# A change to a kernel

A Trainium2 kernel in raw Bass. Each change is traced through the code before it is run; then its result is given, and at the end why.

## The inputs

The reference program's inputs, by name, type and shape:

~~~text
L0_attn_inp: float32 [1, 1024, 256]
L0_attn_rms_w: float32 [256]
L0_attn_w_qkv: float32 [256, 6144]
L0_attn_k_pos: float32 [32, 64, 64]
L0_attn_v_pos: float32 [32, 64, 64]
L0_attn_kc_w: float32 [32, 64, 64, 64]
L0_attn_kc_b: float32 [32, 64]
L0_attn_vc_w: float32 [32, 64, 64, 64]
L0_attn_vc_b: float32 [32, 64]
L0_attn_mem_kv: float32 [2, 32, 4, 64]
L0_attn_w_comb: float32 [256, 96]
L0_attn_b_comb: float32 [96]
L0_attn_w_out: float32 [2048, 256]
L0_ffn_w1: float32 [1024, 256]
L0_ffn_b1: float32 [1024]
L0_ffn_w2: float32 [256, 1024]
L0_ffn_b2: float32 [256]
~~~

## The kernel

This version passes the check below. Parts that the changes do not touch are left out, as marked.

~~~python
from contextlib import ExitStack
import concourse.bass as bass
from concourse import mybir
F32 = mybir.dt.float32
F32R = mybir.dt.float32r
ALU = mybir.AluOpType
ACT = mybir.ActivationFunctionType
AX = mybir.AxisListType
P = 128
S, DIM, H, DH = 1024, 256, 32, 64
W = 128
CBS = 64
NB = S // CBS
T = S // P
KT = DIM // P
NP = H // 2
DFF = 1024
FT = DFF // P
SCALE = DH ** -0.5
NEG = -1e30
LN_EPS, RMS_EPS, Q_EPS = 1e-5, 1.1920929e-07, 1e-8
WARM = 18
ROUND = 1.5 * 2 ** 23
PRO_ITEMS = ([f"{n}{j}" for n in ("xr", "pos") for j in range(4)] + ["k0", "k1", "v0", "v1"]
             + [f"xn{j}" for j in range(4)] + ["q0", "q1", "t0", "t1", "g0", "g1"]
             + [f"{n}{j}" for n in ("w1", "w2") for j in range(4)])
FFN_ITEMS = [f"h{g}_{f}" for g in range(2) for f in range(FT)]
FFN_OUT = [f"f{g}_{j}" for g in range(2) for j in range(2)]
ORDER = PRO_ITEMS + [x for g in range(2) for x in FFN_ITEMS[g * FT:(g + 1) * FT] + FFN_OUT[g * 2:g * 2 + 2]]
RING0 = len(ORDER)
PAIR_ITEMS = ["k0", "k1", "v0", "v1", "q0", "q1", "c0", "c1", "t0", "t1"]
RING_PER_PAIR = len(PAIR_ITEMS)
assert RING0 % 2 == 0 and all(int(x[-1]) % 2 == n % 2 for n, x in enumerate(ORDER))
def layer(nc, inp, rms_w, w_qkv, k_pos, v_pos, kc_w, kc_b, vc_w, vc_b, w_comb, b_comb, w_out,
          w1, b1, w2, b2, out):
    with ExitStack() as ctx:
        def sb(name, shape, dtype=F32, at=ctx):
            return at.enter_context(nc.sbuf_tensor(name, shape, dtype))
        def sem(name):
            return ctx.enter_context(nc.semaphore(name))
        acc = sb("acc", [P, T, DIM])
        xr_h = sb("xr_h", [P, KT, S], F32R)
        xr_l = sb("xr_l", [P, KT, S], F32R)
        pw_h = sb("pw_h", [P, KT, 3, P], F32R)
        pw_l = sb("pw_l", [P, KT, 3, P], F32R)
        pos_T = sb("pos_T", [P, NP, 2, CBS])
        with ExitStack() as early:
            raw = sb("raw", [P, 8192], at=early)
        with ExitStack() as early:
            g_h = sb("g_h", [P, FT, 512], F32R, at=early)
            g_l = sb("g_l", [P, FT, 512], F32R, at=early)
        conv_w = [sb(f"conv_w{s}", [P, 2, DH, CBS]) for s in (1, 0)][::-1]
        proj_w = [sb(f"proj_w{s}", [P, KT, 3, P]) for s in range(2)]
        out_w = [sb(f"out_w{s}", [P, DIM]) for s in range(2)]
        conv_b = [sb(f"conv_b{s}", [P, P]) for s in range(2)]
        with ExitStack() as early:
            xn_h = sb("xn_h", [P, KT, S], F32R, at=early)
            xn_l = sb("xn_l", [P, KT, S], F32R, at=early)
        kqv1 = sb("kqv1", [P, 4, S])
        kz = [[sb(f"kz{s}{h}", [P, S]) for h in range(2)] for s in range(1)]
        kz.append([kqv1[:, 0], kqv1[:, 1]])
        q_T = [sb("q_T0", [P, S]), kqv1[:, 2]]
        v_T = sb("v_T", [P, S])
        v_tok = [sb("v_tok0", [P, T, P]), kqv1[:, 3].rearrange("p (t n) -> p t n", t=T)]
        kvb = sb("kvb", [P, CBS, 64])
        s_neg = sb("s_neg", [P, 2, 2, 2 * W])
        with ExitStack() as early:
            xr_xn = sb("xr_xn", [P, T, DIM], at=early)
            xr_T = sb("xr_T", [P, KT, S], at=early)
        with ExitStack() as early:
            w1_T = sb("w1_T", [P, KT, DFF], F32R, at=early)
            w2_T = sb("w2_T", [P, FT, DIM], F32R, at=early)
        prob = sb("prob", [P, 4, 2, 2 * W])
        turned_o = sb("turned_o", [P, 2, 2, 4 * P])
        prob_T = turned_o[:, 0].rearrange("p a (c n) -> p a c n", c=4)
        o_T = turned_o[:, 1]
        ncol = sb("ncol", [P, T, 2])
        lsum = sb("lsum", [P, T, 2])
        rinv = sb("rinv", [P, T, 2])
        rloc = sb("rloc", [P, T, 2])
        gate_p = sb("gate_p", [P, 2, T, 2])
        gate = sb("gate", [P, NP, 2, T, 2])
        c_s = sb("c_s", [P, T, 2, NB])
        c_e = sb("c_e", [P, T, 2, NB])
        c_f = sb("c_f", [P, T, 2 * NB])
        c_p = sb("c_p", [P, T, 3, 2 * NB], F32R)
        c_m = sb("c_m", [P, T * 2])
        c_l = sb("c_l", [P, T * 2])
        c_r = sb("c_r", [P, T * 2])
        c_g = sb("c_g", [P, T * 2])
        pc_T = sb("pc_T", [P, S], F32R)
# ... lines 92 to 103 left out
        rms_c = sb("rms_c", [P, KT])
        b1_c = sb("b1_c", [P, FT])
        b2_r = sb("b2_r", [P, DIM])
        bc_r = sb("bc_r", [P, 3 * H])
# ... lines 108 to 112 left out
        xr = xc = xr_xn
        w1_s = raw[:, 0:2048].rearrange("p (j c) -> p j c", j=FT)
        w2_s = raw[:, 2048:4096].rearrange("p (j f) -> p j f", j=2)
        pos_raw = raw[:, 4096:6144].rearrange("p (h d) -> p h d", h=H)
# ... lines 117 to 120 left out
        bank = [ctx.enter_context(nc.psum_tensor(f"bank{n}", [P, 512], F32)) for n in range(8)]
# ... lines 122 to 140 left out
        emptied = [sem(f"ring_emptied{n}") for n in range(2)]
# ... lines 142 to 149 left out
        sim_done, sim_read, exp_done = sem("sim_done"), sem("sim_read"), sem("exp_done")
# ... lines 151 to 154 left out
        FREE_SIM, FREE_EXP, FREE_PT, FREE_PV, FREE_Y, FREE_BANK = 2, 4, 4, 2, 3, 1
        def wait_filled(eng, k):
            eng.wait_ge(filled[k % 2], k // 2 + 1)
        def pro(name):
            return ORDER.index(name)
        class Pair:
            def __init__(self, i, s):
                self.i, self.s, self.p = i, s, i * 2 + s
                self.nxt = None if s == -1 else (1 - s)
                self.nxt_use = i + s
            def ordinal_last(self, name):
                return self.p * (RING_PER_PAIR // 2) + (RING0 // 2 + 1)
            def ordinal(self, name):
                return self.p * (RING_PER_PAIR // 2) + (RING0 // 2 + PAIR_ITEMS.index(name) // 2 + 1)
        def ring_wait_free(pe, b, ordinal):
            pe.wait_ge(emptied[b], ordinal - 1)
        block = ctx.enter_context(nc.Block())
        @block.sync
        def _(sp):
            def load_proj(q, s):
                for kt in range(KT):
                    sp.dma_start(proj_w[s][:, kt], w_qkv[kt * P:(kt + 1) * P].rearrange("c (j n) -> c j n", j=3)[:, :, bass.ds(q * P, P)]).then_inc(proj_in[s], 16)
            def load_conv(q, s):
                for kv, src in enumerate((kc_w, vc_w)):
                    for h in range(2):
                        sp.dma_start(conv_w[s][64 * h:64 * h + 64, kv],
                                     src[bass.ds(q * 2 + h, 1)].rearrange("a o i t -> (a i) o t")).then_inc(conv_in[s], 16)
            def load_bias(q, s):
                for kv, src in enumerate((kc_b, vc_b)):
                    for h in range(2):
                        r = 32 * kv + 16 * h
                        sp.dma_start(conv_b[s][r:r + 16, 64 * kv:64 * kv + 64],
                                     src[bass.ds(q * 2 + h, 1)].broadcast_to([16, DH])).then_inc(bias_in[s], 16)
            def load_outw(q, s):
                sp.dma_start(out_w[s][:], w_out[bass.ds(q * P, P)]).then_inc(outw_in[s], 16)
# ... lines 190 to 207 left out
            load_outw(1, 1)
            sp.wait_ge(filled[1], pro("f1_1") // 2 + 1)
            load_conv(1, 1)
            def pair(i, s):
                p = i * 2 + s
                sp.wait_ge(filled[1], p * (RING_PER_PAIR // 2) + (RING0 // 2 - 2))
                load_proj(p + 2, s)
                sp.wait_ge(conv_evac, p + 1)
                load_conv(p + 2, s)
                load_bias(p + 2, s)
                sp.wait_ge(y_done, p * 4 + (FREE_Y + 4))
                load_outw(p + 2, s)
# ... lines 220 to 228 left out
        def _(pool):
            n = [0]
            def link(ins):
                n[0] += 1
                ins.then_inc(pch, 1)
                pool.wait_ge(pch, n[0])
# ... lines 235 to 243 left out
            def split_weights(slot, use, q):
                split_high(slot, use, 0)
                split_high(slot, use, 1)
                split_low(slot, q, 0)
                split_low(slot, q, 1)
            def split_high(slot, use, kt):
                if kt == 0:
                    pool.wait_ge(proj_in[slot], (use + 1) * 32)
                    pool.sem_inc(split_begun, 1)
                pool.tensor_copy(out=pw_h[:, kt], in_=proj_w[slot][:, kt]).then_inc(w_split, 1)
            def split_low(slot, q, kt):
                pool.wait_ge(w_split, q * 4 + (kt + 2))
                pool.tensor_tensor(out=pw_l[:, kt], in0=proj_w[slot][:, kt], in1=pw_h[:, kt], op=ALU.subtract).then_inc(w_split, 1)
                if kt == KT - 1:
                    pool.wait_ge(w_split, q * 4 + 4)
# ... lines 259 to 290 left out
            def build(q, slot, kv):
                for h in range(2):
                    r = slice(64 * h, 64 * h + 64)
                    src = (kz[slot][h] if kv == 0 else v_T)[r, 0:512].rearrange("p (n t) -> p t n", t=CBS)
                    pos = pos_T[r, bass.ds(q, 1), kv].rearrange("p a t -> p (a t)").unsqueeze(2).broadcast_to([64, CBS, NB // 2])
                    c = 32 * kv + 16 * h
                    pool.tensor_tensor(out=kvb[r, :, c:c + NB // 2], in0=src, in1=pos, op=ALU.add).then_inc(bd_ready, 1)
                    pool.wait_ge(bd_ready, q * 4 + (2 * kv + h + 1))
            pool.wait_ge(emptied[0], pro("v0") // 2 + 1)
            pool.wait_ge(emptied[1], pro("pos3") // 2 + 1)
            build(0, 0, 0)
            build(0, 0, 1)
# ... lines 303 to 307 left out
            pool.wait_ge(b2_added, 4)
            pool.wait_ge(filled[1], pro("q1") // 2 + 1)
            split_weights(1, 0, 1)
            for b in range(2):
                pool.wait_ge(filled[b], pro(f"h1_{FT - 2 + b}") // 2 + 1)
            link(pool.memset(kz[1][0][64:128], 0.0))
            link(pool.memset(kz[1][1][0:64], 0.0))
            pool.sem_inc(consts, 1)
            def pair(i, s, prep, split):
                pr = Pair(i, s)
                def scale(b):
                    lo = 0 if b else W
                    pool.wait_ge(r_ready, pr.p * T + (b + 1))
                    pool.tensor_tensor(out=prob[:, b % 4, :, lo:], in0=prob[:, b % 4, :, lo:],
                                       in1=rloc[:, b].unsqueeze(2).broadcast_to([P, 2, 2 * W - lo]), op=ALU.mult).then_inc(p_ready, 1)
                scale(0)
                if prep:
                    pool.wait_ge(conv_done, pr.p + 1)
                    pool.wait_ge(emptied[0], pr.ordinal("k0"))
                    build(pr.p + 1, pr.nxt, 0)
                    pool.wait_ge(emptied[0], pr.ordinal("v0"))
                    build(pr.p + 1, pr.nxt, 1)
                for b in range(1, T):
                    scale(b)
                    if split and b == 2:
                        pool.wait_ge(filled[1], pr.ordinal("q1"))
                    if split and b in (2, 3):
                        split_high(s, i + 1, b - 2)
                    if split and b in (4, 5):
                        split_low(s, pr.p + 2, b - 4)
            with pool.Fori(0, NP // 2 - 1) as i:
                pair(i, 0, True, True)
                pair(i, 1, True, True)
            pair(NP // 2 - 1, 0, True, False)
            pair(NP // 2 - 1, 1, False, False)
        @block.tensor
        def _(pe):
            cnt = [0]
            def item_pro(name, fn):
                k = pro(name)
                if k >= 2:
                    pe.wait_ge(emptied[k % 2], k // 2)
                fn(ring[k % 2]).then_inc(filled[k % 2], 1)
            def tr4(blocks, idn=None):
                def f(ps):
                    for j, a in enumerate(blocks):
                        w = a.shape[0]
                        last = pe.transpose(ps[:, j * w:(j + 1) * w], a, ident[0:w, 0:w])
                    return last
                return f
            def project(j, half):
                def f(ps):
                    parts = [(w, x, kt) for kt in range(KT) for w, x in ((pw_h, xr_h), (pw_l, xr_h), (pw_h, xr_l))]
                    for n, (w, x, kt) in enumerate(parts):
                        last = pe.matmul(ps[:], w[:, kt, j, :], x[:, kt, half * 512:half * 512 + 512],
                                         start=(n == 0), stop=(n == len(parts) - 1))
                    return last
                return f
            def v_back(half):
                return tr4([v_T[:, (4 * half + j) * P:(4 * half + j + 1) * P] for j in range(4)])
            def conv(slot, t0, t1):
                for t in range(t0, t1):
                    g = 64 * (t % 2)
                    last = pe.matmul(p_conv[g:g + 64, 0:128], kvb[:, t, :],
                                     conv_w[slot][:, :, :, t].rearrange("p a o -> p (a o)"),
                                     start=(t < 2), stop=(t >= CBS - 2), skip_group_check=True)
                return last
            pe.wait_ge(consts, 2)
            for _ in range(WARM):
                pe.matmul(p_y[:, 0:P], ident[:], ident[:], start=True, stop=True)
            for kt in range(KT):
                for half in range(2):
                    if kt == 0:
                        pe.wait_ge(xr_ready, 4 * half + 4)
                    item_pro(f"xr{2 * kt + half}", tr4([xr[:, 4 * half + j, kt * P:kt * P + P] for j in range(4)]))
            pe.wait_ge(pos_in, 32)
            for m in range(4):
                item_pro(f"pos{m}", tr4([pos_raw[:, 8 * m + 2 * j:8 * m + 2 * j + 2, :].rearrange("p h d -> p (h d)") for j in range(4)]))
            pe.wait_ge(x_split, 4)
            pe.wait_ge(w_split, 4)
            for half in range(2):
                item_pro(f"k{half}", project(1, half))
            for half in range(2):
                item_pro(f"v{half}", project(2, half))
            pe.wait_ge(wsum, 2)
            pe.matmul(p_y[:, 0:2], ones[:], wstat[:, 0:2], start=True, stop=True).then_inc(wtot, 1)
            pe.wait_ge(xn_ready, T)
            for kt in range(KT):
                for half in range(2):
                    item_pro(f"xn{2 * kt + half}", tr4([xc[:, 4 * half + j, kt * P:kt * P + P] for j in range(4)]))
            for half in range(2):
                item_pro(f"q{half}", project(0, half))
            for half in range(2):
                item_pro(f"t{half}", v_back(half))
            pe.wait_ge(small_in, 64)
            for g in range(2):
                def f(ps, g=g):
                    for j in range(4):
                        for kt in range(KT):
                            last = pe.matmul(ps[:, j * 96:(j + 1) * 96], xr_T[:, kt, (4 * g + j) * P:(4 * g + j + 1) * P],
                                             wcomb[:, kt], start=(kt == 0), stop=(kt == KT - 1))
                    return last
                item_pro(f"g{g}", f)
            pe.wait_ge(wq_ready, 1)
            for kt in range(KT):
                for half in range(2):
                    item_pro(f"w1{2 * kt + half}", tr4([w1_s[:, 4 * half + j, kt * P:kt * P + P] for j in range(4)]))
            pe.wait_ge(wq_ready, 2)
            for m in range(4):
                item_pro(f"w2{m}", tr4([w2_s[:, e, (2 * m + f) * P:(2 * m + f + 1) * P] for f in range(2) for e in range(2)]))
            for g in range(2):
                for b in range(2):
                    pe.wait_ge(emptied[b], pro(f"w2{2 + b}") // 2 + 1)
                for ft in range(FT):
                    def f(ps, g=g, ft=ft):
                        for kt in range(KT):
                            for x in (xn_h, xn_l):
                                last = pe.matmul(ps[:], w1_T[:, kt, ft * P:(ft + 1) * P], x[:, kt, g * 512:g * 512 + 512],
                                                 start=(kt == 0 and x is xn_h), stop=(kt == KT - 1 and x is xn_l))
                        return last
                    item_pro(f"h{g}_{ft}", f)
                for j in range(2):
                    def f(ps, g=g, j=j):
                        for m in range(2):
                            for ft in range(FT):
                                if j == m == 0:
                                    pe.wait_ge(g_split, FT * g + ft + 1)
                                for x in (g_h, g_l):
                                    last = pe.matmul(ps[:, m * DIM:(m + 1) * DIM], x[:, ft, (2 * j + m) * P:(2 * j + m + 1) * P],
                                                     w2_T[:, ft], start=(ft == 0 and x is g_h), stop=(ft == FT - 1 and x is g_l))
                        return last
                    item_pro(f"f{g}_{j}", f)
            pe.wait_ge(bd_ready, 4)
            pe.wait_ge(bd2_ready, 4)
            pe.wait_ge(conv_in[0], 64)
            conv(0, 0, CBS).then_inc(conv_done, 1)
            def sim(p, s, b):
                if b == 1:
                    pe.wait_ge(y_added, p * 4 + FREE_BANK)
                pe.wait_ge(sim_read, p * T + (b + 1))
                lo = (b - 1) * W if b else 0
                for h in range(2):
                    last = pe.matmul(p_sim[b % 2][:, h * 256 + (0 if b else W):(h + 1) * 256], q_T[s][:, b * P:(b + 1) * P],
                                     kz[s][h][:, lo:(b + 1) * W], start=True, stop=True)
                last.then_inc(sim_done, 1)
            def pair(i, s, prep):
                pr = Pair(i, s)
                p, nx = pr.p, pr.nxt
                def item(name, fn):
                    b = int(name[1])
                    ring_wait_free(pe, b, pr.ordinal(name) if prep else pr.ordinal_last(name))
                    fn(ring[b]).then_inc(filled[b], 1)
                def turn_probs(b):
                    pe.wait_ge(p_ready, p * T + (b + 1))
                    pe.wait_ge(pt_evac, p * T + (b + FREE_BANK))
                    for h in range(2):
                        for c in range(0 if b else 1, 2):
                            last = pe.transpose(p_pt[:, (2 * h + c) * P:(2 * h + c + 1) * P],
                                                prob[:, b % 4, h, c * W:(c + 1) * W], ident[:])
                    last.then_inc(pt_done, 1)
                def pv(b):
                    pe.wait_ge(pt_evac, p * T + (b + 1 + FREE_BANK))
                    for c in range(0 if b else 1, 2):
                        for h in range(2):
                            last = pe.matmul(p_o[64 * h:64 * h + 64, (b % 4) * P:(b % 4 + 1) * P],
                                             v_tok[s][:, b - 1 + c, 64 * h:64 * h + 64], prob_T[:, b % 2, 2 * h + c, :],
                                             start=False, stop=True, skip_group_check=True)
                    last.then_inc(pv_done, 1)
                def comp_out(half):
                    pe.wait_ge(emptied[half], pr.ordinal(f"c{half}") if prep else pr.ordinal_last(f"c{half}"))
                    pe.wait_ge(o_evac, p * 2 + (half + FREE_BANK))
                    pe.matmul(p_o[:], cv_bd[:], pc_T[:, half * 512:half * 512 + 512], start=True, stop=False,
                              skip_group_check=True)
                def y(j):
                    half = j // 2
                    if j % 2 == 0:
                        pe.wait_ge(o_evac, p * 2 + (half + 1 + FREE_BANK))
                        pe.wait_ge(outw_in[s], (i + 1) * 16)
                    bank_y = p_y
                    if j < 3:
                        pe.wait_ge(y_added, p * 4 + (j + FREE_BANK))
                    else:
                        pe.wait_ge(sim_read, p * T + (T + FREE_SIM))
                        bank_y = p_sim[1]
                    for m in range(2):
                        c = (2 * (j % 2) + m) * P
                        last = pe.matmul(bank_y[:, m * DIM:(m + 1) * DIM], o_T[:, half, c:c + P], out_w[s][:], start=True, stop=True)
                    last.then_inc(y_done, 1)
                pe.wait_ge(conv_evac, p + 1)
                for h in range(2):
                    pe.matmul(ck_ps[64 * h:64 * h + 64, 16 * h:16 * h + 16], conv_s[:, 0:64], sel[:, 16 * h:16 * h + 16],
                              start=True, stop=True, skip_group_check=True)
                pe.matmul(cv_ps, sel_v[:].rearrange("p a b -> p (a b)"), conv_s[:, 64:128], start=True, stop=True,
                          skip_group_check=True).then_inc(sel_done, 1)
                if prep:
                    pe.wait_ge(w_split, p * 4 + 8)
                    item("k0", project(1, 0))
                    item("k1", project(1, 1))
                pe.wait_ge(ckcv, p + 1)
                pe.wait_ge(pt_evac, p * T + FREE_BANK)
                for g in range(4):
                    last = pe.matmul(p_pt[32 * g:32 * g + 32, 0:256], ck_bd[:], q_T[s][:, g * 256:(g + 1) * 256],
                                     start=True, stop=True, skip_group_check=True)
                last.then_inc(csT_done, 1)
                sim(p, s, 1)
                pe.wait_ge(csT_evac, p + 1)
                for j in range(2):
                    last = pe.transpose(p_conv[:, 256 + j * P:256 + (j + 1) * P], cs_T[:, j * P:(j + 1) * P], ident[:])
                last.then_inc(csim_done, 1)
                if prep:
                    item("v0", project(2, 0))
                    item("v1", project(2, 1))
                if prep:
                    item("q0", project(0, 0))
                    item("q1", project(0, 1))
                turn_probs(0)
                pe.wait_ge(pc_ready, p + 1)
                for half in range(2):
                    def f(ps, half=half):
                        for j in range(4):
                            last = pe.transpose(ps[0:96, j * P:(j + 1) * P],
                                                c_p[:, 4 * half + j].rearrange("p a n -> p (a n)").bitcast(F32), ident[:])
                        return last
                    item(f"c{half}", f)
                sim(p, s, 2)
                comp_out(0)
                for b in range(T):
                    if b:
                        turn_probs(b)
                        if b + 2 < T:
                            sim(p, s, b + 2)
                    if prep:
                        if b == 0:
                            for half in range(2):
                                pe.wait_ge(emptied[half], pr.ordinal(f"v{half}"))
                                item(f"t{half}", v_back(half))
                        else:
                            if b == 1:
                                pe.wait_ge(bd_ready, p * 4 + 8)
                                pe.wait_ge(bd2_ready, p * 4 + 8)
                                pe.wait_ge(conv_in[nx], (pr.nxt_use + 1) * 64)
                                pe.wait_ge(csim_read, p + 1)
                            conv(nx, 8 * (b - 1), 8 * b)
                    if b == 4:
                        comp_out(1)
                    pv(b)
                    if b in (5, 6):
                        y(b - 5)
                if prep:
                    conv(nx, 56, CBS).then_inc(conv_done, 1)
                    sim(p + 1, nx, 0)
                y(2)
                y(3)
            pe.wait_ge(consts, 5)
            sim(0, 0, 0)
            with pe.Fori(0, NP // 2 - 1) as i:
                pair(i, 0, True)
                pair(i, 1, True)
            pair(NP // 2 - 1, 0, True)
            pair(NP // 2 - 1, 1, False)
        @block.scalar
        def _(act):
            def item_pro(name):
                k = pro(name)
                assert k % 2 == 0
                act.wait_ge(filled[0], k // 2 + 1)
                return ring[0]
            def take(name, slot, ps, ins_wait=None):
                if name == "k0":
                    act.copy(kz[slot][0][0:64, 0:512], ps[0:64, :])
                    return act.copy(kz[slot][1][64:128, 0:512], ps[64:128, :])
                if name == "v0":
                    return act.copy(v_T[:, 0:512], ps[:])
                if name == "q0":
                    return act.mul(q_T[slot][:, 0:512], ps[:], SCALE)
                if name == "t0":
                    return act.copy(v_tok[slot][:, 0:4].rearrange("p b n -> p (b n)"), ps[:])
                return act.copy(pc_T[0:96, 0:512], ps[0:96, :])
            def load_table(func):
                act.activation(unused[:, 0:1], unused[:, 1:2], func)
            act.wait_ge(consts, 1)
            load_table(ACT.Sqrt)
            for r in range(2):
                act.wait_ge(rt_in, r + 1)
                act.activation(stat[:, 4 + r], stat[:, 2 + r], ACT.Sqrt).then_inc(rt_out, 1)
            act.wait_ge(rms_in, 16)
            for kt in range(KT):
                ps = item_pro(f"xr{2 * kt}")
                act.activation(xr_T[:, kt, 0:512], ps[:], ACT.Copy, scale=rms_c[:, kt:kt + 1]).then_inc(xr_T_ready, 1)
                act.activation(xr_h[:, kt, 0:512], ps[:], ACT.Copy, scale=rms_c[:, kt:kt + 1]).then_inc(emptied[0], 1)
            for m in range(4):
                wait_filled(act, pro(f"pos{m}"))
                act.copy(pos_T[:, 4 * m:4 * m + 4].rearrange("p a b c -> p (a b c)"), ring[m % 2][:]).then_inc(emptied[m % 2], 1)
            def abs_sums(n, w_s):
                act.wait_ge(w12_in, 32)
                for half in range(2):
                    part = w_s[:, 4 * half:4 * half + 4] if n == 0 else w_s[:, half:half + 1]
                    if n + half:
                        act.wait_ge(wabs, 2 * n + half)
                    act.activation(w_abs.rearrange("p (a b) -> p a b", a=part.shape[1]), part, ACT.Abs,
                                   accum_out=wstat[:, 4 + 2 * n + half:5 + 2 * n + half]).then_inc(wabs, 1)
            act.wait_ge(consts, 3)
            abs_sums(0, w1_s)
            take("k0", 0, item_pro("k0")).then_inc(emptied[0], 1)
            abs_sums(1, w2_s)
            take("v0", 0, item_pro("v0")).then_inc(emptied[0], 1)
            for kt in range(KT):
                for half in range(2):
                    wait_filled(act, pro(f"xn{2 * kt + half}"))
                    act.copy(xn_h[:, kt, 512 * half:512 * half + 512], ring[half][:]).then_inc(xn_h_ready, 1)
            for name in ("q0", "t0"):
                take(name, 0, item_pro(name)).then_inc(emptied[0], 1)
            ps = item_pro("g0")
            act.copy(sig[:, 0:4].rearrange("p b n -> p (b n)"), ps[:, 0:384]).then_inc(emptied[0], 1)
            load_table(ACT.Gelu)
            for kt in range(KT):
                act.activation(w1_T[:, kt, 0:512], item_pro(f"w1{2 * kt}")[:], ACT.Copy, bias=-ROUND).then_inc(emptied[0], 1)
            for m in (0, 2):
                act.activation(w2_T[:, 2 * m:2 * m + 2].rearrange("p f e -> p (f e)"), item_pro(f"w2{m}")[:],
                               ACT.Copy, bias=-ROUND).then_inc(emptied[0], 1)
            act.wait_ge(small_in, 64)
            act.wait_ge(bd_ready, 4)
            for g in range(2):
                for ft in range(FT):
                    k = pro(f"h{g}_{ft}")
                    n = FT * g + ft
                    wait_filled(act, k)
                    if n >= 4:
                        act.wait_ge(g_split, n - 3)
                    act.activation(g_f[ft % 4], ring[k % 2][:], ACT.Gelu, bias=b1_c[:, ft:ft + 1]).then_inc(emptied[k % 2], 1)
                    if ft % 2 == 0:
                        act.wait_ge(emptied[0], k // 2 + 1)
                        act.copy(g_h[:, ft], g_f[ft % 4]).then_inc(gh_ready, 1)
            act.wait_ge(glog, 1)
            act.activation(sig[:], sig[:], ACT.Exp, scale=-1.0).then_inc(gexp, 1)
            def exps(p, b):
                lo = 0 if b else W
                act.wait_ge(sim_read, p * T + (b + 1 + FREE_SIM))
                act.wait_ge(pt_done, p * T + (b + 1))
                for h in range(2):
                    act.activation(prob[:, b % 4, h, lo:], s_neg[:, b % 2, h, lo:], ACT.Exp, bias=ncol[:, b, h:h + 1],
                                   scale=-1.0, accum_out=lsum[:, b, h:h + 1]).then_inc(exp_done, 1)
            def pair(i, s, prep):
                pr = Pair(i, s)
                p = pr.p
                def evac(name):
                    act.wait_ge(filled[0], pr.ordinal(name) if prep else pr.ordinal_last(name))
                    take(name, s if name == "c0" else pr.nxt, ring[0]).then_inc(emptied[0], 1)
                def second_half(name):
                    act.wait_ge(filled[1], pr.ordinal(name))
                    if name == "k1":
                        act.wait_ge(bd2_ready, p * 4 + 6)
                        act.copy(kz[pr.nxt][0][0:64, 512:1024], ring[1][0:64, :])
                        last = act.copy(kz[pr.nxt][1][64:128, 512:1024], ring[1][64:128, :])
                    elif name == "v1":
                        last = act.copy(v_T[:, 512:1024], ring[1][:])
                    else:
                        last = act.mul(q_T[pr.nxt][:, 512:1024], ring[1][:], SCALE)
                    last.then_inc(emptied[1], 1)
                if prep:
                    evac("k0")
                act.wait_ge(csT_done, p + 1)
                act.copy(cs_T[:], p_pt[:, 0:256]).then_inc(csT_evac, 1)
                if prep:
                    second_half("k1")
                if prep:
                    evac("v0")
                act.wait_ge(cs_ready, p + 1)
                act.activation(c_e[:], c_s[:], ACT.Exp).then_inc(ce_ready, 1)
                if prep:
                    second_half("v1")
                exps(p, 1)
                if prep:
                    evac("q0")
                    second_half("q1")
                evac("c0")
                for b in range(T):
                    act.wait_ge(pt_done, p * T + (b + 1 + FREE_PT))
                    act.wait_ge(pv_done, p * T + (b - 1 + FREE_PV))
                    turned = p_pt[:].rearrange("p (a n) -> p a n", a=4)
                    which = slice(0, 4) if b else slice(1, 4, 2)
                    act.copy(prob_T[:, b % 2, which], turned[:, which]).then_inc(pt_evac, 1)
                    if b + 2 < T:
                        exps(p, b + 2)
                    if b == 0 and prep:
                        evac("t0")
                if prep:
                    exps(p + 1, 0)
            act.wait_ge(consts, 5)
            exps(0, 0)
            with act.Fori(0, NP // 2 - 1) as i:
                load_table(ACT.Exp)
                pair(i, 0, True)
                pair(i, 1, True)
            pair(NP // 2 - 1, 0, True)
            pair(NP // 2 - 1, 1, False)
        @block.vector
        def _(dve):
            n = [0]
            def link(ins):
                n[0] += 1
                ins.then_inc(dch, 1)
                dve.wait_ge(dch, n[0])
            def item_pro(name):
                k = pro(name)
                dve.wait_ge(filled[k % 2], k // 2 + 1)
                return ring[k % 2]
            def over(a):
                return a.unsqueeze(2).broadcast_to([P, T, DIM])
# ... lines 717 to 736 left out
            def evac_pro(name, dst, kt=None):
                ps = item_pro(name)
                if kt is None:
                    dve.tensor_copy(dst, ps[:]).then_inc(emptied[1], 1)
                else:
                    dve.tensor_scalar(dst, ps[:], rms_c[:, kt:kt + 1], None, ALU.mult).then_inc(emptied[1], 1)
            def take(name, slot, ps):
                if name == "k1":
                    dve.tensor_copy(kz[slot][0][0:64, 512:1024], ps[0:64, :])
                    return dve.tensor_copy(kz[slot][1][64:128, 512:1024], ps[64:128, :])
                if name == "v1":
                    return dve.tensor_copy(v_T[:, 512:1024], ps[:])
                if name == "q1":
                    return dve.tensor_scalar(q_T[slot][:, 512:1024], ps[:], SCALE, None, ALU.mult)
                if name == "t1":
                    return dve.tensor_copy(v_tok[slot][:, 4:8].rearrange("p b n -> p (b n)"), ps[:])
                return dve.tensor_copy(pc_T[0:96, 512:1024], ps[0:96, :])
            def build(q, kv, ps):
                for h in range(2):
                    r = slice(64 * h, 64 * h + 64)
                    pos = pos_T[r, bass.ds(q, 1), kv].rearrange("p a t -> p (a t)").unsqueeze(2).broadcast_to([64, CBS, NB // 2])
                    c = 32 * kv + 16 * h + NB // 2
                    dve.tensor_tensor(out=kvb[r, :, c:c + NB // 2], in0=ps[r, :].rearrange("p (n t) -> p t n", t=CBS),
                                      in1=pos, op=ALU.add).then_inc(bd2_ready, 1)
            dve.wait_ge(rms_in, 16)
            for kt in range(KT):
                ps = item_pro(f"xr{2 * kt + 1}")
                dve.tensor_scalar(xr_T[:, kt, 512:1024], ps[:], rms_c[:, kt:kt + 1], None, ALU.mult).then_inc(xr_T_ready, 1)
                dve.tensor_scalar(xr_h[:, kt, 512:1024], ps[:], rms_c[:, kt:kt + 1], None, ALU.mult).then_inc(emptied[1], 1)
            dve.wait_ge(xr_T_ready, 4)
            for b in range(2):
                dve.wait_ge(emptied[b], pro(f"xr{2 + b}") // 2 + 1)
            for half in range(2):
                for kt in range(KT):
                    c = slice(512 * half, 512 * half + 512)
                    dve.tensor_tensor(out=xr_l[:, kt, c], in0=xr_T[:, kt, c], in1=xr_h[:, kt, c], op=ALU.subtract).then_inc(x_split, 1)
            for b in range(T):
                dve.tensor_scalar(xc[:, b], acc[:, b], mv[:, b, 0:1], stat[:, 6, b:b + 1], ALU.subtract, ALU.mult).then_inc(xn_ready, 1)
            dve.wait_ge(consts, 3)
            for half in range(2):
                dve.wait_ge(emptied[half], pro(f"pos{2 + half}") // 2 + 1)
            def prep0(name):
                ps = item_pro(name)
                if name in ("k1", "v1"):
                    build(0, int(name == "v1"), ps)
                take(name, 0, ps).then_inc(emptied[1], 1)
            prep0("k1")
            dve.wait_ge(wabs, 4)
            for j in range(2):
                dve.tensor_tensor(out=wstat[:, j:j + 1], in0=wstat[:, 4 + 2 * j:5 + 2 * j], in1=wstat[:, 5 + 2 * j:6 + 2 * j],
                                  op=ALU.add).then_inc(wsum, 1)
            prep0("v1")
            dve.wait_ge(wtot, 1)
            link(dve.tensor_scalar(wstat[:, 2:4], p_y[:, 0:2], 1.0 / (DFF * DIM), Q_EPS, ALU.mult, ALU.max))
            dve.reciprocal(wstat[:, 8:10], wstat[:, 2:4]).then_inc(wscale, 1)
            for kt in range(KT):
                for half in range(2):
                    ps = item_pro(f"xn{2 * kt + half}")
                    c = slice(512 * half, 512 * half + 512)
                    dve.wait_ge(xn_h_ready, 2 * kt + half + 1)
                    dve.tensor_tensor(out=xn_l[:, kt, c], in0=ps[:], in1=xn_h[:, kt, c], op=ALU.subtract).then_inc(emptied[half], 1)
            def ternary(n_w, w_s):
                dve.wait_ge(wscale, 1)
                link(dve.tensor_scalar(w_s, w_s, wstat[:, 8 + n_w:9 + n_w], 1.0, ALU.mult, ALU.min))
                dve.tensor_scalar(w_s, w_s, -1.0, ROUND, ALU.max, ALU.add).then_inc(wq_ready, 1)
            ternary(0, w1_s)
            prep0("q1")
            prep0("t1")
            ternary(1, w2_s)
            dve.wait_ge(small_in, 64)
            ps = item_pro("g1")
            dve.tensor_copy(sig[:, 4:8].rearrange("p b n -> p (b n)"), ps[:, 0:384]).then_inc(emptied[1], 1)
            for b in range(2):
                dve.wait_ge(emptied[b], pro(f"g{b}") // 2 + 1)
            dve.tensor_tensor(out=sig[:], in0=sig[:], in1=bc_r[:].unsqueeze(1).broadcast_to([P, T, 3 * H]), op=ALU.add).then_inc(glog, 1)
            for kt in range(KT):
                ps = item_pro(f"w1{2 * kt + 1}")
                dve.tensor_scalar(w1_T[:, kt, 512:1024], ps[:], -ROUND, None, ALU.add).then_inc(emptied[1], 1)
            for m in (1, 3):
                ps = item_pro(f"w2{m}")
                dve.tensor_scalar(w2_T[:, 2 * m:2 * m + 2].rearrange("p f e -> p (f e)"), ps[:], -ROUND, None, ALU.add).then_inc(emptied[1], 1)
            dve.wait_ge(b2_added, 4)
            for g in range(2):
                for ft in range(FT):
                    n_h = FT * g + ft
                    dve.wait_ge(emptied[ft % 2], pro(f"h{g}_{ft}") // 2 + 1)
                    if ft % 2:
                        link(dve.tensor_copy(g_h[:, ft], g_f[ft % 4]))
                    else:
                        dve.wait_ge(gh_ready, n_h // 2 + 1)
                    dve.tensor_tensor(out=g_l[:, ft], in0=g_f[ft % 4], in1=g_h[:, ft], op=ALU.subtract).then_inc(g_split, 1)
                for j in range(2):
                    ps = item_pro(f"f{g}_{j}")
                    a = acc[:, 4 * g + 2 * j:4 * g + 2 * j + 2].rearrange("p b c -> p (b c)")
                    dve.tensor_tensor(out=a, in0=a, in1=ps[:], op=ALU.add).then_inc(emptied[pro(f"f{g}_{j}") % 2], 1)
            def conv_out(q, slot, use):
                dve.wait_ge(conv_done, q + 1)
                dve.wait_ge(bias_in[slot], (use + 1) * 64)
                dve.tensor_tensor(out=conv_s[:], in0=p_conv[:, 0:128], in1=conv_b[slot][:], op=ALU.add).then_inc(conv_evac, 1)
            dve.wait_ge(gexp, 1)
            link(dve.tensor_scalar(sig[:], sig[:], 1.0, None, ALU.add))
            link(dve.reciprocal(sig[:], sig[:]))
            sg = sig[:].rearrange("p b (q h k) -> p q b h k", h=2, k=3)
            dve.tensor_tensor(out=gate[:, :, 0], in0=sg[:, :, :, :, 0], in1=sg[:, :, :, :, 1], op=ALU.add).then_inc(gates, 1)
            dve.tensor_copy(gate[:, :, 1], sg[:, :, :, :, 2]).then_inc(gates, 1)
            conv_out(0, 0, 0)
            dve.wait_ge(gates, 2)
            CCHAIN, LCHAIN = 9, 8
            def scores(p, b):
                c0 = 0 if b else 1
                dve.wait_ge(sim_done, p * T + (b + 1))
                dve.wait_ge(exp_done, (p * T + b) * 2 + 2)
                dve.sem_inc(step_begun, 1)
                for h in range(2):
                    ins = dve.tensor_tensor_reduce(
                        out=s_neg[:, b % 2, h, c0 * W:].rearrange("p (c j) -> p c j", j=W),
                        in0=p_sim[b % 2][:, h * 256 + c0 * W:(h + 1) * 256].rearrange("p (c j) -> p c j", j=W),
                        in1=mask_l[:, c0:], scale=-1.0, scalar=-NEG * 2, op0=ALU.add, op1=ALU.min,
                        accum_out=ncol[:, b, h:h + 1])
                ins.then_inc(sim_read, 1)
            def pair(i, s, prep):
                pr = Pair(i, s)
                p = pr.p
                c, l = [0], [0]
                def link_c(ins):
                    c[0] += 1
                    ins.then_inc(cchain, 1)
                    dve.wait_ge(cchain, p * CCHAIN + c[0])
                def build_half(name):
                    if name == "k1":
                        dve.wait_ge(filled[1], pr.ordinal(name))
                        build(p + 1, 0, ring[1])
                    else:
                        dve.wait_ge(emptied[1], pr.ordinal(name))
                        build(p + 1, 1, v_T[:, 512:1024])
                def evac(name):
                    dve.wait_ge(filled[1], pr.ordinal(name) if prep else pr.ordinal_last(name))
                    take(name, s if name == "c1" else pr.nxt, ring[1]).then_inc(emptied[1], 1)
                def row_scale(b):
                    l[0] += 1
                    dve.wait_ge(exp_done, (p * T + b) * 2 + (2 + FREE_EXP))
                    dve.reciprocal(rinv[:, b], lsum[:, b]).then_inc(lchain, 1)
                    dve.wait_ge(lchain, p * LCHAIN + l[0])
                    dve.tensor_tensor(out=rloc[:, b], in0=rinv[:, b], in1=gate_p[:, 0, b], op=ALU.mult).then_inc(r_ready, 1)
                def y_add(j):
                    dve.wait_ge(y_done, p * 4 + (j + 1 + FREE_Y))
                    dve.wait_ge(y_added, p * 4 + (j + FREE_BANK))
                    a = acc[:, 2 * j:2 * j + 2].rearrange("p b c -> p (b c)")
                    dve.tensor_tensor(out=a, in0=a, in1=(p_y if j < 3 else p_sim[1])[:], op=ALU.add).then_inc(y_added, 1)
                def o_out(half):
                    dve.wait_ge(pv_done, p * T + (4 * half + 4 + FREE_PV))
                    dve.wait_ge(y_done, p * 4 + (2 * half - 2 + FREE_Y))
                    dve.tensor_copy(o_T[:, half], p_o[:]).then_inc(o_evac, 1)
                dve.wait_ge(sel_done, p + 1)
                for h in range(2):
                    dve.tensor_copy(ck_bd[64 * h:64 * h + 64, 16 * h:16 * h + 16], ck_ps[64 * h:64 * h + 64, 16 * h:16 * h + 16])
                link_c(dve.tensor_tensor(out=cv_f[0:96].rearrange("p (h o) -> p h o", h=2), in0=cv_ps.unsqueeze(1).broadcast_to([96, 2, DH]),
                                         in1=block_m[0:96], op=ALU.mult))
                link_c(dve.tensor_copy(cv_bd[0:96], cv_f[0:96]))
                dve.tensor_tensor(out=cv_bd[64:96], in0=cv_f[64:96], in1=cv_bd[64:96], op=ALU.subtract).then_inc(ckcv, 1)
                link_c(dve.tensor_copy(gate_p[:].rearrange("p a b c -> p (a b c)"), gate[:, bass.ds(p, 1)].rearrange("p q a b c -> p (q a b c)")))
                row_scale(0)
# ... lines 899 to 920 left out
                for b in range(T):
# ... lines 922 to 926 left out
                    if b == 0 and prep:
                        evac("t1")
                    if b in (6, 7):
                        y_add(b - 6)
# ... lines 931 to 944 left out
_INS = ["L0_attn_inp", "L0_attn_rms_w", "L0_attn_w_qkv", "L0_attn_k_pos", "L0_attn_v_pos", "L0_attn_kc_w",
        "L0_attn_kc_b", "L0_attn_vc_w", "L0_attn_vc_b", "L0_attn_w_comb", "L0_attn_b_comb", "L0_attn_w_out",
        "L0_ffn_w1", "L0_ffn_b1", "L0_ffn_w2", "L0_ffn_b2"]
def kernel(**inputs):
# ... lines 949 to 954 left out
    for name in _INS:
        a = _np.ascontiguousarray(inputs[name])
        arrays[f"in_{name}_dram"] = a
        args.append(nc.dram_tensor(f"in_{name}_dram", a.shape, _mybir.dt.from_np(a.dtype), kind="ExternalInput").ap())
    args.append(nc.dram_tensor("out_0_dram", (1, S, DIM), F32, kind="ExternalOutput").ap())
# ... lines 960 to 963 left out
~~~

## The check

Each version is built for the chip and then run in the instruction-level simulator with its race detector on. The run must end, and the outputs must be finite and agree with the reference within bounds. A version can fail by a data race, a semaphore race, a deadlock, NaN or inf, wrong values, a read of memory that it has not written, or a refusal by the build. The simulator fills memory that was never written with NaN and refuses most reads of bytes that still belong to an earlier tile. The race detector takes semaphore waits and drains, with what follows from them, as order. Queue order serves between TensorE's matmuls and transposes, except in the row-tile case below; on another engine it does not order a compute instruction's write after an earlier compute instruction's read, whatever the distance. It also counts as data races, when nothing orders them, two engines on one PSUM bank and 32-partition quadrant, reads included; two matmuls from different row tiles of one tiling mode into one bank and quadrant; and two Pool instructions in which different Q7 cores both read or both write the same 16 partitions, the cores being counted from each operand's start partition. A wait on an engine's compute instruction covers its earlier compute instructions. Most reads of SBUF or PSUM bytes last written under another tensor's name are refused, padding included.

## Change 1, to the kernel above

~~~diff
--- before.py
+++ after.py
@@ -22,11 +22,11 @@
 WARM = 18
 ROUND = 1.5 * 2 ** 23
 PRO_ITEMS = ([f"{n}{j}" for n in ("xr", "pos") for j in range(4)] + ["k0", "k1", "v0", "v1"]
-             + [f"xn{j}" for j in range(4)] + ["q0", "q1", "t0", "t1", "g0", "g1"]
+             + [f"xn{j}" for j in range(4)] + ["t0", "t1", "g0", "g1"]
              + [f"{n}{j}" for n in ("w1", "w2") for j in range(4)])
 FFN_ITEMS = [f"h{g}_{f}" for g in range(2) for f in range(FT)]
 FFN_OUT = [f"f{g}_{j}" for g in range(2) for j in range(2)]
-ORDER = PRO_ITEMS + [x for g in range(2) for x in FFN_ITEMS[g * FT:(g + 1) * FT] + FFN_OUT[g * 2:g * 2 + 2]]
+ORDER = PRO_ITEMS + [x for g in range(2) for x in FFN_ITEMS[g * FT:(g + 1) * FT] + FFN_OUT[g * 2:g * 2 + 2]] + ["q0", "q1"]
 RING0 = len(ORDER)
 PAIR_ITEMS = ["k0", "k1", "v0", "v1", "q0", "q1", "c0", "c1", "t0", "t1"]
 RING_PER_PAIR = len(PAIR_ITEMS)
@@ -396,8 +396,6 @@
                 for half in range(2):
                     item_pro(f"xn{2 * kt + half}", tr4([xc[:, 4 * half + j, kt * P:kt * P + P] for j in range(4)]))
             for half in range(2):
-                item_pro(f"q{half}", project(0, half))
-            for half in range(2):
                 item_pro(f"t{half}", v_back(half))
             pe.wait_ge(small_in, 64)
             for g in range(2):
@@ -437,6 +435,8 @@
                                                      w2_T[:, ft], start=(ft == 0 and x is g_h), stop=(ft == FT - 1 and x is g_l))
                         return last
                     item_pro(f"f{g}_{j}", f)
+            for half in range(2):
+                item_pro(f"q{half}", project(0, half))
             pe.wait_ge(bd_ready, 4)
             pe.wait_ge(bd2_ready, 4)
             pe.wait_ge(conv_in[0], 64)
@@ -615,8 +615,7 @@
                 for half in range(2):
                     wait_filled(act, pro(f"xn{2 * kt + half}"))
                     act.copy(xn_h[:, kt, 512 * half:512 * half + 512], ring[half][:]).then_inc(xn_h_ready, 1)
-            for name in ("q0", "t0"):
-                take(name, 0, item_pro(name)).then_inc(emptied[0], 1)
+            take("t0", 0, item_pro("t0")).then_inc(emptied[0], 1)
             ps = item_pro("g0")
             act.copy(sig[:, 0:4].rearrange("p b n -> p (b n)"), ps[:, 0:384]).then_inc(emptied[0], 1)
             load_table(ACT.Gelu)
@@ -638,6 +637,7 @@
                     if ft % 2 == 0:
                         act.wait_ge(emptied[0], k // 2 + 1)
                         act.copy(g_h[:, ft], g_f[ft % 4]).then_inc(gh_ready, 1)
+            take("q0", 0, item_pro("q0")).then_inc(emptied[0], 1)
             act.wait_ge(glog, 1)
             act.activation(sig[:], sig[:], ACT.Exp, scale=-1.0).then_inc(gexp, 1)
             def exps(p, b):
@@ -800,7 +800,6 @@
                 link(dve.tensor_scalar(w_s, w_s, wstat[:, 8 + n_w:9 + n_w], 1.0, ALU.mult, ALU.min))
                 dve.tensor_scalar(w_s, w_s, -1.0, ROUND, ALU.max, ALU.add).then_inc(wq_ready, 1)
             ternary(0, w1_s)
-            prep0("q1")
             prep0("t1")
             ternary(1, w2_s)
             dve.wait_ge(small_in, 64)
@@ -833,6 +832,7 @@
                 dve.wait_ge(conv_done, q + 1)
                 dve.wait_ge(bias_in[slot], (use + 1) * 64)
                 dve.tensor_tensor(out=conv_s[:], in0=p_conv[:, 0:128], in1=conv_b[slot][:], op=ALU.add).then_inc(conv_evac, 1)
+            prep0("q1")
             dve.wait_ge(gexp, 1)
             link(dve.tensor_scalar(sig[:], sig[:], 1.0, None, ALU.add))
             link(dve.reciprocal(sig[:], sig[:]))
~~~

### Trace

1. Hunks in order.
   - `PRO_ITEMS` loses `q0`, `q1`, and `ORDER` gains them at its end.
   - PE: `project(0, half)` moves from before `v_back` to after the `f{g}_{j}` items.
   - ACT: `take("q0", ...)` moves after the Gelu loop.
   - DVE: `prep0("q1")` moves from before `prep0("t1")` to before the `gexp` wait.
   - Touched: `ring[0..1]`, `filled`, `emptied`, `q_T[0]`, `pw_h`/`pw_l`, `xr_h`/`xr_l`, and every `pro(...)` number after `xn3`.

2. Counts. `PRO_ITEMS` is 8+4+4+4+8 = 28, and FFN is 16+4 = 20. With two q items `RING0` stays 50. Indices are t0 = 20, g0 = 22, w10 = 24, h0_0 = 28, f0_0 = 36, h1_0 = 38, f1_1 = 47, q0 = 48, q1 = 49. Each parity matches its last digit, so the assert holds. In pair 0, k0 has ordinal 26, as before.

3. Ring handshake. PE q0 waits `emptied[0]` >= 24, whose 24th increment is DVE's f1_0. ACT q0 waits `filled[0]` >= 25 and makes `emptied[0]` 25. DVE q1 waits `filled[1]` >= 25 after emptying f1_1. DVE's and ACT's increments are chained through PE, so a mixed count cannot meet a wait early.

4. Are the q operands still intact so late? Pool overwrites `pw_h` in `split_weights(1, 0, 1)` only after `filled[1], pro("q1") // 2 + 1` = 25, which is q1 complete and covers q0 on PE. `xr_h` and `xr_l` are allocated on `ctx` ahead of the early blocks, and no printed later write touches them. `q_T0` is its own tensor, not part of `kqv1`. The operands hold.

5. Does the later Pool wait close a cycle? Pool blocks until q1 is filled. That needs f1_0 and f1_1 emptied by DVE, which needs `g_split`, `gh_ready` and Gelu on ACT. None of those printed steps needs the delayed split, the memsets or the final `consts` increment. PE asks for `consts` 5 only after q1. No cycle appears.

6. SP. `pro("f1_1") // 2 + 1` becomes 24, exactly f1_1, so `g_h`/`g_l` reads are over before `load_conv(1, 1)`. `pair` at p = 0 waits 23 for `load_proj(2, 0)`; `proj_w[0]` was already split before prologue k0 (`w_split` 4). At p = 1 it waits 28, past k1 at 26, which follows `w_split` 8. This closes.

7. Who first reads `q_T[0]`, and what orders that read? `sim(0, 0, 0)` uses `q_T[s][:, 0:128]`, bytes ACT writes in `act.mul(q_T[slot][:, 0:512], ps[:], SCALE)`. The signal for that write is `emptied[0]` = 25. In the old order, PE's later ring items waited on `emptied[0]` past q0's count. Now q0 is the last prologue item on ring 0.

8. PE's waits from q0 to the sim:
   - q1 waits `emptied[1]` >= 24, which is DVE's f1_1.
   - `bd_ready` 4 is Pool's early build, and `bd2_ready` 4 is DVE's k1 and v1.
   - `conv_in[0]` 64 is DMA.
   - `consts` 5: the printed late increment comes from Pool after waits on `filled`, which PE raises before ACT's copy. The ACT body is printed whole and never increments `consts`.
   - `sim_read` >= 1.

9. Could `sim_read` carry the order? `exps` waits `b + 1 + FREE_SIM` with `FREE_SIM` = 2, so starting increments worth 2 exist, and `sim(0,0,0)` passes on them. Their place is left out. They would help if DVE issued them after `gexp`, since ACT raises `gexp` after q0. No printed line shows this.

10. Where does PE first wait on `emptied[0]` >= 25? It is in `item("k0", ...)` inside `pair(0, 0)`, behind `sim(0, 0, 0)`. The Trainium skill's overview says engines run in parallel and synchronize only through semaphores, so the 64 conv matmuls in between are delay, not order. The upper half, DVE q1, is first read by the csT matmuls and block sims after `conv_evac`, which DVE raises after q1. That half closes.

11. Other moved neighbours: t0 and t1 still wait on v0/v1 emptied through ring predecessors (t0 at k = 20 needs `emptied[0]` >= 10). `glog` is raised by DVE before the FFN, so ACT's later `gexp` does not stall.

12. Ranking. The ring counts, aliases and progress hold. The remaining fault is PE's read of `q_T[0][:, 0:128]` against ACT's q0 write, with no printed semaphore path. Values would likely come out right in time, yet the detector should report a data race. The doubt is the unseen place of the starting increments.

Verdict before the run: it fails with a data race (chance of passing: 17 in 100).

### Result

The version failed with a data race.

~~~text
RaceCondition: Single-core race (core 0)
READ(q_T0) without proper synchronization with prior op WRITE(q_T0) which is Activation instruction #54, but this READ is only synchronized with Activation instructions through #53.
Prior Instruction I-2344 : ACT Activation wait:S[ring_filled0]>=25 out=[dt.float32@q_T0_set:[[1024, 128], [1, 512]]] in=[dt.float32@bank0_set:[[512, 128], [1, 512]], 0, 0.125, 0] func=ActivationFunctionType.Identity  update:S[ring_emptied0]++1
Current Instruction I-1103 :  PE Matmult wait:S[sim_read]>=1 out=[dt.float32@bank3_set+128:[[512, 128], [1, 128]]] in=[dt.float32@kz00_set:[[1024, 128], [1, 128]], dt.float32@q_T0_set:[[1024, 128], [1, 128]]] start_tensor_calc=True stop_tensor_calc=True tile_size=(128, 128) tile_position=(0, 0) 
~~~

## Trying a fix

Steps 7 and 10 found it. The read is I-1103, `sim(0, 0, 0)`, waiting `sim_read` >= 1; the write is I-2344, Activation #54, PE being ordered only through #53. A repair can supply `emptied[0]` >= 25 after the late q0, before that sim.

~~~diff
--- before.py
+++ after.py
@@ -560,4 +560,5 @@
                 y(3)
             pe.wait_ge(consts, 5)
+            pe.wait_ge(emptied[0], pro("q0") // 2 + 1)
             sim(0, 0, 0)
             with pe.Fori(0, NP // 2 - 1) as i:
~~~

q0 has index 48, so the new wait asks for 25, the count that ACT's q0 copy raises. ACT needs only `filled[0]` >= 25, already raised by PE, so no cycle forms. The next `emptied[0]` increment follows pair 0's k0 and is ordered after the wait. The q1 half reaches PE through `conv_evac`. A hidden fault in left-out lines that use shifted `pro` numbers is the main risk. Chance of passing: 88 in 100.

The patched version passed the check.

The run confirms the cause and the wait; the patched version was not run on a chip. The patch cures the fault and keeps `q0` and `q1` at the end of `ORDER`. It adds only the order that the read needs, and gives up the overlap of that first sim with ACT's copy. The pass bears out the forecast that no cycle forms.

## Why change 1 failed

The rule that decides the case is in the Trainium skill's architecture page: engines run in parallel and synchronize only through semaphores. Before the change, `q0` had index 16 and ordinal 9, and `t0` on PE waited for `emptied[0]` >= 9, so the order came free. A chip has the same hazard; the 64 conv steps only delay the read and likely hide it (not run).

The trace in hindsight. Steps 7, 8 and 10 decided it, and the message confirms their cause. Step 2 is false in "t0 = 20, g0 = 22, w10 = 24": twelve items up to `v1` and four `xn` put them at 16, 18 and 20; h0_0 = 28 onward is right. Step 11 repeats it in "t0 at k = 20 needs `emptied[0]` >= 10": k is 16 and the wait is 8, which still covers `v0` at ordinal 6. Step 8 says that PE raises the `filled` counts before ACT's copy; q1's `filled[1]` = 25 has no order against that copy either way, so its conclusion about `consts` stands. Step 9 rested on left-out lines, the starting increments of `sim_read`. The result settles that doubt: the wait for `sim_read` >= 1 gave PE no order over ACT's `q0` write.

To carry over. When an item of a ring moves later in the order, check that each consumer of the evacuated data on another engine has a wait that orders it after that evacuation, directly or through another semaphore, since the slot-reuse wait of a later item may have been the only order.
